# A change to a kernel

A Trainium2 kernel in raw Bass. Each change is traced through the code before it is run; then its result is given, and at the end why.

## The inputs

From the reference program:

~~~python
kernel_name = 'mk_cond_resid_d4_seqx_r4_7bdc89'
~~~

The reference program's inputs, by name, type and shape:

~~~text
x: float32 [128, 64, 1024]
itok_B_8_3872: int32 [128]
itok_B_3_7: int32 [128]
itok_B_4_50: int32 [128]
itok_B_0_31: int32 [128]
L0_cond_log_dt: float32 [64]
L0_cond_C: float32 [64, 64, 2]
L0_cond_log_A_real: float32 [64, 64]
L0_cond_A_imag: float32 [64, 64]
L0_cond_D: float32 [64]
L1_cond_A: float32 [8, 1024, 16]
L1_cond_B: float32 [8, 16, 1024]
L2_cond_A: float32 [64, 1024, 16]
L2_cond_B: float32 [64, 16, 1024]
L3_cond_weights: float32 [32, 64, 64]
L3_cond_biases: float32 [32, 1, 64]
~~~

## The kernel

This version passes the check below. Parts that the changes do not touch are left out, as marked.

~~~python
from contextlib import ExitStack
import concourse.bass as bass
from concourse import mybir
F32 = mybir.dt.float32
F16 = mybir.dt.float16
I32 = mybir.dt.int32
U8 = mybir.dt.uint8
ALU = mybir.AluOpType
ACT = mybir.ActivationFunctionType
P = 128
B = 128
H = 64
L = 1024
J = L // P
N = 64
R = 16
N1, N2, NS = 8, 64, 32
Q = B // 2
G = 1 + N2 * R // P
TC = 32
KPAD = L + P
HALF, QUARTER = L // 2, L // 4
TW, DW = L - QUARTER, QUARTER + P
CH = H // 2
A_SCALE = 64.0
GROW = N1 * R * N2
U = 4
# ... lines 28 to 36 left out
def storage(nc, ctx):
    m = Storage()
    def sb(name, shape, dt):
        return ctx.enter_context(nc.sbuf_tensor(name, shape, dt))
    m.k_rows = nc.dram_tensor("k_rows", (H, 2, KPAD), F16).ap()
    m.d_rows = nc.dram_tensor("d_rows", (H, 2, L), F16).ap()
    m.x1_rows = nc.dram_tensor("x1_rows", (B, H, L), F32).ap()
    m.a_rows = nc.dram_tensor("a_rows", (2 * (N1 + N2) * R, L), F16).ap()
    m.g_rows = nc.dram_tensor("g_rows", (GROW + R, R), F32).ap()
    m.xt = sb("xt", [P, U, L], F32)
    m.toep = sb("toep", [P, U, 2, TW], F16)
    m.diff = sb("diff", [P, U, 2, 2, DW], F16)
    m.common = sb("common", [P, QUARTER], F32)
    m.xS = sb("xS", [P, 2, 2, P], F32)
    m.xSh = sb("xSh", [P, 2, 2, P], F16)
    m.xSl = sb("xSl", [P, 2, 2, P], F16)
    m.xTh = sb("xTh", [P, 2, J, P], F16)
    m.xTl = sb("xTl", [P, 2, J, P], F16)
    m.bt = sb("bt", [P, N1 + N2, 2, J, R], F16)
    m.iwh = sb("iwh", [P, Q, P], F16)
    m.iwl = sb("iwl", [P, Q, P], F16)
    m.g_pairs = sb("g_pairs", [64, Q, 2, R], F32)
    m.own = sb("own", [P, 2, H], F32)
    m.own_g = sb("own_g", [64, 2, R], F32)
    m.mask = sb("mask", [P, L], U8)
    m.ident = sb("ident", [P, P], F32)
    m.eye2 = sb("eye2", [P, H], F32)
    m.x1h = sb("x1h", [P, U, L], F16)
    m.x1l = sb("x1l", [P, U, L], F16)
    m.bsel = sb("bsel", [P, 2, 4, 2, J, R], F16)
    m.asel = sb("asel", [P, U, L], F16)
    m.outt = sb("outt", [P, 2, L], F32)
    m.ids = sb("ids", [P, 4, B], I32)
    m.sel_ids = sb("sel_ids", [1, Q, 2, 2], I32)
# ... lines 71 to 87 stand in the diff
    m.khl = sb("khl", [P, 2, CH * TC], F16)
    m.ps = ctx.enter_context(nc.psum_tensor("ps", [P, 8, 512], F32))
    def sem(name):
        return ctx.enter_context(nc.semaphore(name))
    m.x_loaded = [sem(f"x_loaded{u}") for u in range(XU)]
    m.toep_loaded = [sem(f"toep_loaded{u}") for u in range(U)]
    m.k_rest_stored = sem("k_rest_stored")
# ... lines 95 to 99 left out
    m.turned = m.ps[:, 0:2, :].rearrange("p s (j n) -> p (s j) n", n=P)
# ... lines 101 to 107 left out
def natural_b(m):
    return m.bsel[:].rearrange("p a b c d e -> p (a b c d e)").bitcast(F32)
def transposed_a(m):
    return m.asel[:, 0:2, :], m.asel[:, 2:4, :].rearrange("p s (j n) -> p s j n", j=J)
def by_adapter(turned):
    return turned.rearrange("p j (a r) -> p a j r", r=R)
def group_rows(m):
    return m.a_rows.rearrange("(s n) t -> n s t", s=2)
def load_toeplitz(m, sp, h, u):
    row = h * (2 * KPAD)
    sp.dma_start(m.toep[:, u, :, :], bass.AP(m.k_rows.tensor, row + QUARTER, [[1, P], [KPAD, 2], [1, TW]])).then_inc(m.toep_loaded[u], 16)
    sp.dma_start(m.diff[:, u, :, :, :],
                 bass.AP(m.d_rows.tensor, h * (2 * L), [[1, P], [HALF, 4], [1, DW]])).then_inc(m.toep_loaded[u], 16)
def turn_x(nc, m, u):
    for j in range(J):
        last = nc.tensor.transpose(m.turned[:, j, :], x_slot(m, u)[:, j * P:(j + 1) * P], m.ident[:])
# ... lines 124 to 127 left out
def low_x(nc, m, dve, h, u):
    V = nc.vector
    dve.wait_ge(m.xTh_ready, h + 1)
    V.tensor_tensor(m.xTl[:, u % 2, :, :], m.turned, m.xTh[:, u % 2, :, :], ALU.subtract).then_inc(m.xTl_ready, 1)
    both, high = m.xS[:, u % 2, :, :], m.xSh[:, u % 2, :, :]
    dve.wait_ge(m.second_copied, h + 1)
    V.tensor_tensor(both, m.turned[:, 0:2, :], both, ALU.add).then_inc(m.xS_step, 1)
    dve.wait_ge(m.xS_step, 2 * h + 1)
    V.tensor_copy(high, both).then_inc(m.xS_step, 1)
    dve.wait_ge(m.xS_step, 2 * h + 2)
    V.tensor_tensor(m.xSl[:, u % 2, :, :], both, high, ALU.subtract).then_inc(m.xS_ready, 1)
def load_x1(m, sp, p, u):
    sp.dma_start(m.xt[:, u, :], m.x1_rows.rearrange("b c t -> (b c) t")[bass.ds(p * P, P), :]).then_inc(m.x1_loaded[u], 16)
def setup_stage(nc, m, x, lens, id1, id2, id3, log_dt, C, log_A_real, A_imag, D, A1, B1, bias):
    ps, ident = m.ps, m.ident
    V, S, PE = nc.vector, nc.scalar, nc.tensor
    with ExitStack() as ctx:
        def sb(name, shape, dt):
            return ctx.enter_context(nc.sbuf_tensor(name, shape, dt))
        def sem(name):
            return ctx.enter_context(nc.semaphore(name))
# ... lines 149 to 182 left out
        at, a1c = transposed_a(m)
# ... lines 184 to 216 left out
        with nc.Block() as block:
            @block.sync
            def _(sp):
# ... lines 220 to 229 left out
                for n, v in enumerate((lens, id1, id2, id3)):
                    sp.dma_start(m.ids[:, n, :], v.rearrange("(o b) -> o b", o=1).broadcast_to([P, B])).then_inc(ids_loaded, 16)
# ... lines 232 to 236 left out
                sp.dma_start(m.g_rows[GROW:GROW + R, :], ident[0:R, 0:R]).then_inc(m.g_stored, 16)
# ... lines 238 to 254 left out
            def _(gp):
# ... lines 256 to 267 left out
                for dst, s in ((decay_v, 0), (decay_u, 1)):
                    gp.tensor_tensor(over_h(dst), par[:, 0, :].unsqueeze(2).broadcast_to([P, H, TC]),
                                     step[:, s, :].unsqueeze(1).broadcast_to([P, H, TC]), ALU.mult).then_inc(products, 1)
# ... lines 271 to 274 left out
            def _(act):
# ... lines 276 to 279 left out
                S.activation(m.bt[:, 0:N1, 0, :, :], by_adapter(blocks(2)), ACT.Copy).then_inc(b_high, 1)
                act.wait_ge(a_turned, 1)
                S.activation(at[:, 0, :].rearrange("p (t k) -> p t k", k=J),
                             blocks(4).rearrange("p k t -> p t k"), ACT.Copy, scale=A_SCALE).then_inc(a_high, 1)
# ... lines 284 to 301 left out
                S.activation(a1c[:, 0, :, :], blocks(2), ACT.Copy, scale=A_SCALE).then_inc(a1_high, 1)
            @block.tensor
            def _(pe):
# ... lines 305 to 341 left out
            def _(dve):
# ... lines 343 to 385 left out
                V.tensor_tensor(t(9), t(6), t(8), ALU.subtract).then_inc(angle_ready, 1)
# ... lines 387 to 416 left out
                dve.sem_inc(packed_ready, 1)
                dve.wait_ge(packed_turned, 1)
                V.tensor_copy(par[:], ps[:, 7, 0:4 * H].rearrange("p (n h) -> p n h", n=4)).then_inc(par_ready, 1)
# ... lines 420 to 425 left out
                V.scalar_tensor_tensor(turns_u, cos_u, MAGIC, turns_u, ALU.subtract, ALU.subtract).then_inc(turns_u_ready, 1)
# ... lines 427 to 437 left out
                for half in range(2):
                    hs = slice(half * H // 2, (half + 1) * H // 2)
                    cut = slice(half * H // 2 * TC, (half + 1) * H // 2 * TC)
# ... lines 441 to 454 left out
                    dve.sem_inc(uv_ready, 1)
                def complete_k(q):
# ... lines 457 to 459 left out
                    V.tensor_tensor(k0, k0, k0add[rows, :], ALU.add).then_inc(k_ready, 1)
                def k_low(q):
                    rows = slice(64 * q, 64 * q + 64)
                    dve.wait_ge(k_high, q + 1)
                    V.tensor_tensor(khl[rows, 1, :], k_out[rows, :], khl[rows, 0, :], ALU.subtract).then_inc(khl_ready, 1)
                complete_k(0)
                dve.wait_ge(b_high, 1)
                V.tensor_tensor(m.bt[:, 0:N1, 1, :, :], by_adapter(blocks(2)), m.bt[:, 0:N1, 0, :, :], ALU.subtract).then_inc(b_low, 1)
# ... lines 468 to 471 left out
                V.scalar_tensor_tensor(at[:, 1, :].rearrange("p (t k) -> p t k", k=J), turned, A_SCALE,
                                       at[:, 0, :].rearrange("p (t k) -> p t k", k=J), ALU.mult, ALU.subtract).then_inc(a_low, 1)
# ... lines 474 to 477 left out
                V.scalar_tensor_tensor(a1c[:, 1, :, :], blocks(2), A_SCALE, a1c[:, 0, :, :], ALU.mult, ALU.subtract).then_inc(a1_low, 1)
                dve.wait_ge(ids_loaded, 80)
                step_of(V.tensor_copy(idf[:], m.ids[:]))
# ... lines 481 to 488 left out
                link(V.tensor_copy(m.bias_t[:], ps[:, 4, 0:Q]))
                dve.wait_ge(a1_low, 1)
                dve.wait_ge(b_low, 1)
def channel_stage(nc, m, x, W, A2, B2):
    ps, ident = m.ps, m.ident
    V, S, PE, GP = nc.vector, nc.scalar, nc.tensor, nc.gpsimd
    TURNS = H // XU
    GROUPED = (G - 1) // 2
    PAIR_TURNS = Q // U
    with ExitStack() as ctx:
        def sem(name):
            return ctx.enter_context(nc.semaphore(name))
        tmp = ctx.enter_context(nc.sbuf_tensor("tmp", [P, 2, Q], F32))
        cols = ctx.enter_context(nc.sbuf_tensor("row_cols", [P, 10], F32))
        row_step, rows_ready = sem("row_step"), sem("rows_ready")
        x1_stored = [sem(f"x1_stored{u}") for u in range(XU)]
        low_done = sem("low_done")
        conv_done = sem("conv_done")
# ... lines 507 to 517 stand in the diff
        w_low = sem("w_low")
        g_kept = sem("g_kept")
        b_loaded, a_loaded, a_ordered = sem("b_loaded"), sem("a_loaded"), sem("a_ordered")
        b_turned, a_turned = sem("b_turned"), sem("a_turned")
        b_high, b_low, a_high, a_low = sem("b_high"), sem("b_low"), sem("a_high"), sem("a_low")
        g_done = sem("g_done")
        g_out_ready = sem("g_out_ready")
        nat_b = natural_b(m)
        nat_a = m.outt[:, 0, :]
        by_k = m.outt[:, 1, :]
        at, a1c = transposed_a(m)
        g_out = m.g_out[:]
        conv_low = ps[:, 4, :]
        def conv_high(h2):
            return ps[:, 5 + h2, :]
        conv_common = ps[:, 7, 0:QUARTER]
        group_turned = ps[:, 2:4, :].rearrange("p s (j n) -> p (s j) n", n=P)
        group_g = ps[:, 2, 0:P]
        def turns(eng, body):
            body(0, first=True)
            with eng.Fori(1, GROUPED) as i:
                body(i, group=True, next_group=True)
            body(GROUPED, group=True)
            with eng.Fori(GROUPED + 1, TURNS - 1) as i:
                body(i)
            body(TURNS - 1, last=True)
        with nc.Block() as block:
            @block.sync
            def _(sp):
                def load_x(h, u):
                    sp.dma_start(x_slot(m, u), x[:, bass.ds(h, 1), :].rearrange("b o t -> b (o t)")).then_inc(m.x_loaded[u], 16)
                def body(i, first=False, last=False, group=False, next_group=False):
                    if first:
                        for h in range(3, XU - 1):
                            load_x(h, h)
                    for u in range(XU):
                        h = i * XU + u
                        if not (last and u > U):
                            if not (first and u == 0):
                                sp.wait_ge(conv_done, h)
                            load_toeplitz(m, sp, h + 3, (u + 3) % U)
                        if first and u == 0:
                            load_group(1)
                        if group and u % U == 2:
                            g = 2 * i - 1 + u // U
                            if next_group or u < U:
                                sp.wait_ge(b_turned, g)
                                sp.wait_ge(a_ordered, g)
                                load_group(g + 1)
                        if not (last and u):
                            v = (u + XU - 1) % XU
                            if not (first and u == 0):
                                sp.wait_ge(x1_stored[v], 16 * (i + (1 if u else 0)))
                            load_x(h + XU - 1, v)
                        if first and u == U - 1:
                            sp.wait_ge(m.k_rest_stored, 64)
                        if group and u % U == U - 1:
                            g = 2 * i - 1 + u // U
                            sp.wait_ge(g_out_ready, g + 1)
                            rows = m.g_rows[0:GROW, :].rearrange("(n a) r -> n a r", n=P)
                            sp.dma_start(rows[:, bass.ds((g - 1) * 8, 8), :], g_out.rearrange("p (a r) -> p a r", r=R)).then_inc(m.g_stored, 16)
                            sp.dma_start(group_rows(m)[bass.ds(g * P, P), :, :], at).then_inc(m.a_stored, 16)
                def load_group(g):
                    sp.dma_start(nat_b, B2.rearrange("a r t -> (a r) t")[bass.ds((g - 1) * P, P), :]).then_inc(b_loaded, 16)
                    sp.dma_start(nat_a.rearrange("p (a n) -> p a n", a=8),
                                 A2.rearrange("a (p k) r -> p a (k r)", k=J)[:, bass.ds((g - 1) * 8, 8), :]).then_inc(a_loaded, 16)
                turns(sp, body)
                sp.wait_ge(m.a_stored, 16 * G)
                for u in range(XU):
                    sp.wait_ge(x1_stored[u], 16 * (TURNS + (1 if u == XU - 1 else 0)))
                for p in range(3):
                    load_x1(m, sp, p, p)
# ... lines 590 to 649 stand in the diff
                    act.wait_ge(low_ready, h + 1)
                    act.wait_ge(x1_ready, h + 1)
                    act.dma_start(m.x1_rows[:, bass.ds(h, 1), :].rearrange("b o t -> b (o t)"), x_slot(m, u)).then_inc(x1_stored[u], 16)
                def body(i, first=False, last=False, group=False, next_group=False):
                    for u in range(XU):
                        h = i * XU + u
                        g = 2 * i - 1 + u // U
                        if not (first and u == 0):
                            act.wait_ge(m.xT_done, h + 1)
                            if not (first and u < 2):
                                act.wait_ge(conv_done, h - 1)
                            high_x(nc, m, u)
                        if not (first and u < 2):
                            store_x1(h - 2, (u - 2) % XU)
                        if group and u % U == 0:
                            act.wait_ge(a_loaded, 16 * g)
                            S.activation(by_k.rearrange("p (k a r) -> p k a r", k=J, a=8),
                                         nat_a.rearrange("p (a k r) -> p k a r", a=8, k=J), ACT.Copy).then_inc(a_ordered, 1)
                        if group and u % U == 1:
                            act.wait_ge(b_turned, g)
                            S.activation(m.bt[:, bass.ds(g * 8, 8), 0, :, :], by_adapter(group_turned), ACT.Copy).then_inc(b_high, 1)
                        if group and u % U == 2:
                            act.wait_ge(a_turned, g)
                            act.wait_ge(m.a_stored, 16 * g)
                            S.activation(at[:, 0, :].rearrange("p (t k) -> p t k", k=J),
                                         group_turned.rearrange("p k t -> p t k"), ACT.Copy, scale=A_SCALE).then_inc(a_high, 1)
                        if group and u % U == 3:
                            act.wait_ge(g_done, g)
                            act.wait_ge(m.g_stored, 16 * g)
                            S.activation(g_out, group_g, ACT.Copy, scale=1 / A_SCALE).then_inc(g_out_ready, 1)
                act.sem_inc(g_out_ready, 1)
                turns(act, body)
                store_x1(H - 2, XU - 2)
                for half, ready in enumerate((low_ready, x1_ready)):
                    act.wait_ge(ready, H)
                    cut = slice(half * HALF, (half + 1) * HALF)
                    act.dma_start(m.x1_rows[:, H - 1, cut], x_slot(m, XU - 1)[:, cut]).then_inc(x1_stored[XU - 1], 16)
            @block.vector
            def _(dve):
                def selection_rows():
# ... lines 690 to 733 left out
                    dve.sem_inc(rows_ready, 1)
                def body(i, first=False, last=False, group=False, next_group=False):
                    for u in range(XU):
                        h = i * XU + u
                        g = 2 * i - 1 + u // U
                        xt = x_slot(m, u)
                        if not (last and u == XU - 1):
                            low_x(nc, m, dve, h + 1, u + 1)
                        dve.wait_ge(low_done, h + 1)
                        dve.sem_inc(held, 1)
                        V.copy_predicated(xt[:, 0:HALF], m.mask[:, 0:HALF], conv_low[:, ::-1]).then_inc(low_ready, 1)
                        dve.wait_ge(conv_done, h + 1)
                        V.tensor_copy(m.common[:], conv_common).then_inc(common_added, 1)
                        dve.wait_ge(common_added, 2 * h + 1)
                        high = conv_high(u % 2)
                        V.tensor_tensor(high.rearrange("p (q n) -> p q n", q=2), high.rearrange("p (q n) -> p q n", q=2),
                                        m.common[:].unsqueeze(1).broadcast_to([P, 2, QUARTER]), ALU.add).then_inc(common_added, 1)
                        dve.wait_ge(common_added, 2 * h + 2)
                        dve.sem_inc(held, 1)
                        V.copy_predicated(xt[:, HALF:L], m.mask[:, HALF:L], high[:, ::-1]).then_inc(x1_ready, 1)
                        if group and u % U == 0:
                            dve.wait_ge(b_high, g)
                            cut = bass.ds(g * 8, 8)
                            V.tensor_tensor(m.bt[:, cut, 1, :, :], by_adapter(group_turned), m.bt[:, cut, 0, :, :], ALU.subtract).then_inc(b_low, 1)
                        if group and u % U == 1:
                            dve.wait_ge(a_high, g)
                            V.scalar_tensor_tensor(at[:, 1, :].rearrange("p (t k) -> p t k", k=J), group_turned.rearrange("p k t -> p t k"), A_SCALE,
                                                   at[:, 0, :].rearrange("p (t k) -> p t k", k=J), ALU.mult, ALU.subtract).then_inc(a_low, 1)
# ... lines 762 to 764 left out
            def _(pe):
# ... lines 766 to 770 left out
                def convolve(i, u, early):
# ... lines 772 to 790 left out
                    high = conv_high(u % 2)
# ... lines 792 to 811 left out
                def turn_a(g):
                    pe.wait_ge(a_ordered, g)
                    pe.wait_ge(b_low, g)
                    for k in range(J):
                        last = PE.transpose(group_turned[:, k, :], by_k[:, k * P:(k + 1) * P], ident[:])
                    last.then_inc(a_turned, 1)
                def join(g):
                    pe.wait_ge(a_low, g)
                    for j in range(J):
                        for k, (a, b) in enumerate(((0, 0), (0, 1), (1, 0))):
                            last = PE.matmul(group_g, a1c[:, a, j, :], m.bt[:, bass.ds(g * 8, 8), b, j, :],
                                             start=(j == 0 and k == 0), stop=(j == J - 1 and k == 2))
                    last.then_inc(g_done, 1)
                def body(i, first=False, last=False, group=False, next_group=False):
                    for u in range(XU):
                        if not (last and u == XU - 1):
                            turn(i, u + 1)
                        convolve(i, u, first and u < 2)
                        if group and u % U < 3:
                            (turn_b, turn_a, join)[u % U](2 * i - 1 + u // U)
                turns(pe, body)
def pair_stage(nc, m, out):
    ps, ident = m.ps, m.ident
    V, S, PE, GP = nc.vector, nc.scalar, nc.tensor, nc.gpsimd
    TURNS = Q // U
    with ExitStack() as ctx:
        def sem(name):
            return ctx.enter_context(nc.semaphore(name))
# ... lines 840 to 846 stand in the diff
        turned_done, z_done, qt_done, mq_done, o_done = (sem(n) for n in ("turned_done", "z_done", "qt_done", "mq_done", "o_done"))
        x1Th_ready, x1Tl_ready = sem("x1Th_ready"), sem("x1Tl_ready")
        x1h_ready, x1l_ready = sem("x1h_ready"), sem("x1l_ready")
        zh_ready, zl_ready, qt_ready, qh_ready, ql_ready = (sem(n) for n in ("zh_ready", "zl_ready", "qt_ready", "qh_ready", "ql_ready"))
# ... lines 851 to 857 stand in the diff
            body(0, True, False)
            with eng.Fori(1, TURNS - 1) as i:
                body(i, False, False)
            body(TURNS - 1, False, True)
        with nc.Block() as block:
            @block.sync
            def _(sp):
                def store(p, u):
                    sp.wait_ge(out_ready, p + 1)
                    sp.dma_start(out_dst[bass.ds(p * P, P), :], m.outt[:, u % 2, :]).then_inc(out_stored[u % 2], 16)
                def body(i, first, last):
                    for u in range(U):
                        p = i * U + u
                        if not (last and u):
                            if not (first and u == 0):
                                sp.wait_ge(x1l_ready, p)
                            load_x1(m, sp, p + 3, (u + 3) % U)
                        if not (first and u < 2):
                            store(p - 2, u)
                turns(sp, body)
                store(Q - 2, 0)
                store(Q - 1, 1)
                for u in range(2):
# ... lines 881 to 911 stand in the diff
                    act.wait_ge(turned_done, p + 1)
                    if u >= 2:
                        act.wait_ge(z_done, p - 1)
                    S.activation(m.xTh[:, u % 2, :, :], psT, ACT.Copy).then_inc(x1Th_ready, 1)
                def high(p, u, count):
                    act.wait_ge(m.x1_loaded[u % U], count)
                    S.activation(m.x1h[:, u % U, :], m.xt[:, u % U, :], ACT.Copy).then_inc(x1h_ready, 1)
                def body(i, first, last):
                    for u in range(U):
                        p = i * U + u
                        if not (first and u < 2):
                            act.wait_ge(o_done, p - 1)
                            if not (first and u < 4):
                                act.wait_ge(out_stored[u % 2], 16 * (2 * i + u // 2 - 1))
                            S.activation(m.outt[:, u % 2, :], ps[:, 2 + 2 * (u % 2):4 + 2 * (u % 2), :].rearrange("p s n -> p (s n)"),
                                         ACT.Identity, bias=m.bias_t[:, bass.ds(p - 2, 1)]).then_inc(out_ready, 1)
                        if not (first and u == 0):
                            high_q(p - 1, u - 1)
                        if not (last and u == 3):
                            high_turned(p + 1, (u + 1 if first else 2 + (u + 1) % 2))
                            high(p + 1, u + 1, 16 * (i + 1 + (u + 1) // U))
                def high_q(p, u):
                    act.wait_ge(mq_done, p + 1)
                    S.activation(m.qh[:, u % 2, :], psM, ACT.Copy).then_inc(qh_ready, 1)
                high_turned(0, 0)
                high(0, 0, 16)
                turns(act, body)
                high_q(Q - 1, 1)
                for u in range(2):
                    act.wait_ge(o_done, Q - 1 + u)
                    act.wait_ge(out_stored[u], 16 * (Q // 2 - 1))
                    S.activation(m.outt[:, u, :], ps[:, 2 + 2 * u:4 + 2 * u, :].rearrange("p s n -> p (s n)"),
                                 ACT.Identity, bias=m.bias_t[:, Q - 2 + u:Q - 1 + u]).then_inc(out_ready, 1)
            @block.vector
            def _(dve):
# ... lines 947 to 976 stand in the diff
                            V.tensor_copy(m.qt[rows, part], psQ[rows, part]).then_inc(qt_ready, 1)
# ... lines 978 to 988 stand in the diff
            def _(pe):
                def turn(p, u, count):
                    pe.wait_ge(m.x1_loaded[u % U], count)
                    for j in range(J):
                        last = PE.transpose(psT[:, j, :], m.xt[:, u % U, j * P:(j + 1) * P], ident[:])
                    last.then_inc(turned_done, 1)
                def mix(p, u, bank, early):
# ... lines 996 to 999 left out
                    o = ps[:, 2 + 2 * (u % 2) + bank, :]
                    cut = slice(bank * 512, bank * 512 + 512)
                    for k, (w, xp) in enumerate(((m.iwh, m.x1h), (m.iwh, m.x1l), (m.iwl, m.x1h))):
                        PE.matmul(o, w[:, bass.ds(p, 1), :].rearrange("p o d -> p (o d)"), xp[:, u, cut], start=(k == 0), stop=False)
                def turn_q(p, u):
                    pe.wait_ge(qt_ready, 2 * p + 2)
                    pe.wait_ge(m_selected, 2 * p + 2)
                    PE.matmul(psM, m.mp[:, u % 2, :, :].rearrange("p c n -> p (c n)"), m.qt[:], start=True, stop=True).then_inc(mq_done, 1)
                def add_adapters(p, u, count):
                    pe.wait_ge(ql_ready, p + 1)
                    pe.wait_ge(a_gathered[u], count)
                    for bank in range(2):
# ... lines 1012 to 1018 stand in the diff
                        p = i * U + u
                        has_prev = not (first and u == 0)
                        pu = (u - 1) % U
                        pe.wait_ge(x1Tl_ready, p + 1)
                        if not (last and u == 3):
                            turn(p + 1, u + 1, 16 * (i + 1 + (u + 1) // U))
                        if has_prev:
                            turn_q(p - 1, pu)
                        pe.wait_ge(b_selected, 4 * p + 4)
                        for j in range(J):
                            for k, (xT, b) in enumerate(((m.xTh, 0), (m.xTh, 1), (m.xTl, 0))):
                                done = PE.matmul(psZ, xT[:, u % 2, j, :], m.bsel[:, u % 2, :, b, j, :],
                                                 start=(j == 0 and k == 0), stop=(j == J - 1 and k == 2))
                        done.then_inc(z_done, 1)
                        if has_prev:
                            mix(p - 1, pu, 0, first and u < 3)
                            mix(p - 1, pu, 1, False)
                        pe.wait_ge(zl_ready, p + 1)
                        if has_prev:
                            pe.wait_ge(ql_ready, p)
                        for k, (z, w) in enumerate(((m.zh, m.iwh), (m.zh, m.iwl), (m.zl, m.iwh))):
                            done = PE.matmul(psQ, z[:], w[:, bass.ds(p, 1), :].rearrange("p o d -> p (o d)"), start=(k == 0), stop=(k == 2))
                        done.then_inc(qt_done, 1)
                        if has_prev:
                            add_adapters(p - 1, pu, 16 * (i + 1) if u else 16 * i)
                turn(0, 0, 16)
                turns(pe, body)
                turn_q(Q - 1, 3)
# ... lines 1047 to 1072 left out
~~~

## The check

Each version is built for the chip and then run in the instruction-level simulator with its race detector on. The run must end, and the outputs must be finite and agree with the reference within bounds. A version can fail by a data race, a semaphore race, a deadlock, NaN or inf, wrong values, a read of memory that it has not written, or a refusal by the build. The simulator fills memory that was never written with NaN and refuses most reads of bytes that still belong to an earlier tile.

## Change 1, to the kernel above

~~~diff
--- before.py
+++ after.py
@@ -71,17 +71,16 @@
     m.idx_a = sb("idx_a", [P, Q], I32)
     m.idx_g = sb("idx_g", [P, Q], I32)
     m.idx_w = sb("idx_w", [P, Q], I32)
-    m.idx_now = sb("idx_now", [P, U, 2], I32)
     m.bias_t = sb("bias_t", [P, Q], F32)
-    m.zh = sb("zh", [P, 64], F16)
-    m.zl = sb("zl", [P, 64], F16)
-    m.qt = sb("qt", [64, P], F32)
-    m.mp = sb("mp", [64, 2, 2, 64], F32)
+    m.zh = sb("zh", [P, P], F16)
+    m.zl = sb("zl", [P, P], F16)
+    m.qt = sb("qt", [P, P], F32)
+    m.mp = sb("mp", [P, 2, 2, 64], F32)
     m.qh = sb("qh", [P, 2, P], F16)
-    m.ql = sb("ql", [64, 2, P], F16)
-    m.wnow = sb("wnow", [P, U, H], F32)
-    m.wboth = sb("wboth", [P, 2, P], F32)
-    m.gnow = sb("gnow", [64, U, R], F32)
+    m.ql = sb("ql", [P, 2, P], F16)
+    m.wnow = sb("wnow", [P, 2 * U, H], F32)
+    m.wboth = sb("wboth", [P, U, P], F32)
+    m.gnow = sb("gnow", [64, 2 * U, R], F32)
     m.idf = sb("idf", [P, 4, B], F32)
     m.g_out = sb("g_out", [P, P], F32)
     m.colf = sb("colf", [P, 4], F32)
@@ -507,11 +506,10 @@
         common_added = sem("common_added")
         low_ready = sem("low_ready")
         x1_ready = sem("x1_ready")
-        idx_copied = sem("idx_copied")
         held = sem("held")
         held_gather = sem("held_gather")
-        w_gathered = [sem(f"w_gathered{u}") for u in range(U)]
-        g_gathered = [sem(f"g_gathered{u}") for u in range(U)]
+        w_gathered = [sem(f"w_gathered{u}") for u in range(2 * U)]
+        g_gathered = [sem(f"g_gathered{u}") for u in range(2 * U)]
         w_both = sem("w_both")
         w_plus = sem("w_plus")
         w_high = sem("w_high")
@@ -590,60 +588,55 @@
             @block.gpsimd
             def _(gp):
                 w_src = W.rearrange("s c d -> (s c) d")
-                def gather_w(q, v):
-                    GP.tensor_copy(m.idx_now[:, v, 0:1], m.idx_w[:, bass.ds(q, 1)]).then_inc(idx_copied, 1)
-                    gp.wait_ge(idx_copied, q + 1)
+                def gather_w(q):
+                    v = q % (2 * U)
                     gp.sem_inc(held_gather, 1)
                     gp.indirect_dma_start(m.wnow[:, v, :], None, w_src,
-                                          bass.IndirectOffsetOnAxis(ap=m.idx_now[:, v, 0:1], axis=0)).then_inc(w_gathered[v], 16)
-                def keep_w(i, first=False, last=False):
-                    for u in range(U):
-                        q = i * U + u
-                        if not (last and u):
-                            if not (first and u == 0):
-                                gp.wait_ge(w_both, q)
-                            gather_w(q + 3, (u + 3) % U)
-                        gp.wait_ge(w_gathered[u], 16 * (i + 1))
-                        GP.tensor_tensor(m.wnow[:, u, :], m.wnow[:, u, :], m.eye2[:], ALU.add).then_inc(w_plus, 1)
-                        gp.wait_ge(w_plus, q + 1)
-                        both = m.wboth[:, u % 2, :]
-                        GP.tensor_tensor(both.rearrange("p (b d) -> p b d", b=2), m.wnow[:, u:u + 1, :].broadcast_to([P, 2, H]),
-                                         m.own[:], ALU.mult).then_inc(w_both, 1)
-                        gp.wait_ge(w_both, q + 1)
-                        high = m.iwh[:, bass.ds(q, 1), :].rearrange("p o d -> p (o d)")
-                        GP.tensor_copy(high, both).then_inc(w_high, 1)
-                        gp.wait_ge(w_high, q + 1)
-                        GP.tensor_tensor(m.iwl[:, bass.ds(q, 1), :].rearrange("p o d -> p (o d)"), both, high,
-                                         ALU.subtract).then_inc(w_low, 1)
-                def gather_g(q, v):
-                    GP.tensor_copy(m.idx_now[:, v, 1:2], m.idx_g[:, bass.ds(q, 1)]).then_inc(idx_copied, 1)
-                    gp.wait_ge(idx_copied, Q + q + 1)
+                                          bass.IndirectOffsetOnAxis(ap=m.idx_w[:, q:q + 1], axis=0)).then_inc(w_gathered[v], 16)
+                def keep_w(k):
+                    slots = slice(U * (k % 2), U * (k % 2) + U)
+                    pairs = slice(U * k, U * k + U)
+                    for v in range(U * (k % 2), U * (k % 2) + U):
+                        gp.wait_ge(w_gathered[v], 16 * (k // 2 + 1))
+                    GP.tensor_tensor(m.wnow[:, slots, :], m.wnow[:, slots, :],
+                                     m.eye2[:].unsqueeze(1).broadcast_to([P, U, H]), ALU.add).then_inc(w_plus, 1)
+                    gp.wait_ge(w_plus, k + 1)
+                    if k:
+                        gp.wait_ge(w_low, k)
+                    GP.tensor_tensor(m.wboth[:].rearrange("p q (b d) -> p q b d", b=2),
+                                     m.wnow[:, slots, :].unsqueeze(2).broadcast_to([P, U, 2, H]),
+                                     m.own[:].unsqueeze(1).broadcast_to([P, U, 2, H]), ALU.mult).then_inc(w_both, 1)
+                    gp.wait_ge(w_both, k + 1)
+                    GP.tensor_copy(m.iwh[:, pairs, :], m.wboth[:]).then_inc(w_high, 1)
+                    gp.wait_ge(w_high, k + 1)
+                    GP.tensor_tensor(m.iwl[:, pairs, :], m.wboth[:], m.iwh[:, pairs, :], ALU.subtract).then_inc(w_low, 1)
+                def gather_g(q):
+                    v = q % (2 * U)
                     gp.sem_inc(held_gather, 1)
                     gp.indirect_dma_start(m.gnow[:, v, :], None, m.g_rows,
-                                          bass.IndirectOffsetOnAxis(ap=m.idx_now[0:64, v, 1:2], axis=0)).then_inc(g_gathered[v], 16)
-                def keep_g(i, first=False, last=False):
-                    for u in range(U):
-                        q = i * U + u
-                        if not (last and u):
-                            if not (first and u == 0):
-                                gp.wait_ge(g_kept, q)
-                            gather_g(q + 3, (u + 3) % U)
-                        gp.wait_ge(g_gathered[u], 16 * (i + 1))
-                        GP.tensor_tensor(m.g_pairs[:, bass.ds(q, 1), :, :].rearrange("p o b r -> p (o b) r"),
-                                         m.gnow[:, u:u + 1, :].broadcast_to([64, 2, R]), m.own_g[:], ALU.mult).then_inc(g_kept, 1)
-                def all_pairs(gather, keep):
-                    for q in range(3):
-                        gather(q, q)
-                    keep(0, first=True)
-                    with gp.Fori(1, PAIR_TURNS - 1) as i:
-                        keep(i)
-                    keep(PAIR_TURNS - 1, last=True)
+                                          bass.IndirectOffsetOnAxis(ap=m.idx_g[0:64, q:q + 1], axis=0)).then_inc(g_gathered[v], 16)
+                def keep_g(k):
+                    slots = slice(U * (k % 2), U * (k % 2) + U)
+                    for v in range(U * (k % 2), U * (k % 2) + U):
+                        gp.wait_ge(g_gathered[v], 16 * (k // 2 + 1))
+                    GP.tensor_tensor(m.g_pairs[:, U * k:U * k + U, :, :], m.gnow[:, slots, :].unsqueeze(2).broadcast_to([64, U, 2, R]),
+                                     m.own_g[:].unsqueeze(1).broadcast_to([64, U, 2, R]), ALU.mult).then_inc(g_kept, 1)
+                def all_pairs(gather, keep, read):
+                    for q in range(U):
+                        gather(q)
+                    for k in range(PAIR_TURNS):
+                        if k < PAIR_TURNS - 1:
+                            if k:
+                                gp.wait_ge(read, k)
+                            for q in range(U * (k + 1), U * (k + 2)):
+                                gather(q)
+                        keep(k)
                 gp.wait_ge(rows_ready, 1)
-                all_pairs(gather_w, keep_w)
+                all_pairs(gather_w, keep_w, w_both)
                 gp.wait_ge(m.g_stored, 16 * G)
-                all_pairs(gather_g, keep_g)
-                gp.wait_ge(w_low, Q)
-                gp.wait_ge(g_kept, Q)
+                all_pairs(gather_g, keep_g, g_kept)
+                gp.wait_ge(w_low, PAIR_TURNS)
+                gp.wait_ge(g_kept, PAIR_TURNS)
             @block.scalar
             def _(act):
                 def store_x1(h, u):
@@ -840,7 +833,6 @@
         a_gathered = [sem(f"a_gathered{u}") for u in range(U)]
         out_stored = [sem(f"out_stored{u}") for u in range(2)]
         cleared = sem("cleared")
-        a_idx = sem("a_idx")
         held_gather = sem("held_gather")
         b_selected = sem("b_selected")
         m_selected = sem("m_selected")
@@ -851,7 +843,7 @@
         out_ready = sem("out_ready")
         psT = ps[:, 0:2, :].rearrange("p s (j n) -> p (s j) n", n=P)
         psZ = ps[:, 6, 0:64]
-        psQ = ps[0:64, 7, 0:P]
+        psQ = ps[:, 7, 0:P]
         psM = ps[:, 7, P:2 * P]
         out_dst = out.rearrange("b c t -> (b c) t")
         def turns(eng, body):
@@ -881,31 +873,51 @@
                     sp.wait_ge(out_stored[u], 16 * (Q // 2))
             @block.gpsimd
             def _(gp):
+                def load_ids(p):
+                    _, ids = nc.values_load_multi_w_load_instructions(
+                        m.sel_ids[:].rearrange("o q b l -> o (q b l)")[:, 4 * p:4 * p + 4 * U],
+                        engines=(mybir.EngineType.Pool,), min_val=0, max_val=N2 - 1,
+                        skip_runtime_bounds_check_because="an adapter's number is below the count of its table's adapters")
+                    return ids
+                def select(ids, u):
+                    for n in range(4):
+                        table = m.bt[:, N1:, :, :, :] if n % 2 else m.bt[:, 0:N2, :, :, :]
+                        GP.tensor_copy(m.bsel[:, u % 2, n, :, :, :].rearrange("p s j r -> p (s j r)"),
+                                       table[:, bass.ds(ids[n], 1), :, :, :].rearrange("p o s j r -> p (o s j r)")).then_inc(b_selected, 1)
+                def gather_a(p):
+                    gp.sem_inc(held_gather, 1)
+                    gp.indirect_dma_start(m.asel[:, p % U, :], None, m.a_rows,
+                                          bass.IndirectOffsetOnAxis(ap=m.idx_a[:, p:p + 1], axis=0)).then_inc(a_gathered[p % U], 16)
+                ids = load_ids(0)
+                select(ids[0:4], 0)
+                for p in range(U):
+                    gather_a(p)
                 GP.memset(m.qt[:], 0.0).then_inc(cleared, 1)
                 GP.memset(m.mp[:], 0.0).then_inc(cleared, 1)
-                gp.wait_ge(cleared, 2)
+                GP.memset(m.zh[:], 0.0).then_inc(cleared, 1)
+                GP.memset(m.zl[:], 0.0).then_inc(cleared, 1)
+                gp.wait_ge(cleared, 4)
                 for slot in range(2):
                     for copy in range(2):
                         for b in range(2):
                             GP.tensor_copy(m.mp[32 * b:32 * b + 32, slot, copy, 32 * b:32 * b + R],
                                            ident[32 * b:32 * b + 32, 32 * b:32 * b + R]).then_inc(cleared, 1)
-                gp.wait_ge(cleared, 10)
-                def body(i, first, last):
-                    for u in range(U):
-                        p = i * U + u
-                        if not first:
-                            gp.wait_ge(o_done, p - U + 1)
-                        GP.tensor_copy(m.idx_now[:, u, 0:1], m.idx_a[:, bass.ds(p, 1)]).then_inc(a_idx, 1)
-                        gp.wait_ge(a_idx, p + 1)
-                        gp.sem_inc(held_gather, 1)
-                        gp.indirect_dma_start(m.asel[:, u, :], None, m.a_rows,
-                                              bass.IndirectOffsetOnAxis(ap=m.idx_now[:, u, 0:1], axis=0)).then_inc(a_gathered[u], 16)
-                        if not (first and u < 2):
-                            gp.wait_ge(mq_done, p - 1)
-                        for copy in range(2):
-                            GP.tensor_copy(m.mp[:, u % 2, copy, :].rearrange("p (b l r) -> p b l r", b=2, l=2)[:, :, 1, :],
-                                           m.g_pairs[:, bass.ds(p, 1), :, :].rearrange("p o b r -> p (o b) r")).then_inc(m_selected, 1)
-                turns(gp, body)
+                gp.wait_ge(cleared, 12)
+                for p in range(Q):
+                    if p + 1 < Q:
+                        if (p + 1) % U == 0:
+                            ids = load_ids(p + 1)
+                        if p:
+                            gp.wait_ge(z_done, p)
+                        select(ids[4 * ((p + 1) % U):4 * ((p + 1) % U) + 4], p + 1)
+                    if p >= 2:
+                        gp.wait_ge(mq_done, p - 1)
+                    for copy in range(2):
+                        GP.tensor_copy(m.mp[0:64, p % 2, copy, :].rearrange("p (b l r) -> p b l r", b=2, l=2)[:, :, 1, :],
+                                       m.g_pairs[:, p, :, :]).then_inc(m_selected, 1)
+                    if 1 <= p <= Q - U:
+                        gp.wait_ge(o_done, p)
+                        gather_a(p + U - 1)
             @block.scalar
             def _(act):
                 def high_turned(p, u):
@@ -947,30 +959,15 @@
                 def low_turned(p, u):
                     dve.wait_ge(x1Th_ready, p + 1)
                     V.tensor_tensor(m.xTl[:, u % 2, :, :], psT, m.xTh[:, u % 2, :, :], ALU.subtract).then_inc(x1Tl_ready, 1)
-                def load_ids(p, pairs):
-                    _, ids = nc.values_load_multi_w_load_instructions(
-                        m.sel_ids[:].rearrange("o q b l -> o (q b l)")[:, bass.ds(4 * p, 4 * pairs)],
-                        engines=(mybir.EngineType.DVE,), min_val=0, max_val=N2 - 1,
-                        skip_runtime_bounds_check_because="an adapter's number is below the count of its table's adapters")
-                    return ids
-                def select(ids, u):
-                    for n in range(4):
-                        table = m.bt[:, N1:, :, :, :] if n % 2 else m.bt[:, 0:N2, :, :, :]
-                        V.tensor_copy(m.bsel[:, u % 2, n, :, :, :].rearrange("p s j r -> p (s j r)"),
-                                      table[:, bass.ds(ids[n], 1), :, :, :].rearrange("p o s j r -> p (o s j r)")).then_inc(b_selected, 1)
                 def body(i, first, last):
                     for u in range(U):
                         p = i * U + u
                         dve.wait_ge(z_done, p + 1)
-                        V.tensor_scalar(m.zh[:], psZ, 1 / A_SCALE, None, ALU.mult).then_inc(zh_ready, 1)
+                        V.tensor_scalar(m.zh[:, 0:64], psZ, 1 / A_SCALE, None, ALU.mult).then_inc(zh_ready, 1)
                         dve.wait_ge(zh_ready, p + 1)
-                        V.scalar_tensor_tensor(m.zl[:], psZ, 1 / A_SCALE, m.zh[:], ALU.mult, ALU.subtract).then_inc(zl_ready, 1)
+                        V.scalar_tensor_tensor(m.zl[:, 0:64], psZ, 1 / A_SCALE, m.zh[:, 0:64], ALU.mult, ALU.subtract).then_inc(zl_ready, 1)
                         if not (last and u == 3):
                             low_turned(p + 1, u + 1)
-                        if u == 0:
-                            ids = load_ids(p + 2, 2 if last else U)
-                        if not (last and u >= 2):
-                            select(ids[4 * u:4 * u + 4], u)
                         dve.wait_ge(qt_done, p + 1)
                         for b in range(2):
                             rows, part = slice(32 * b, 32 * b + 32), slice(64 * b, 64 * b + 64)
@@ -978,11 +975,8 @@
                         dve.wait_ge(x1h_ready, p + 1)
                         V.tensor_tensor(m.x1l[:, u, :], m.xt[:, u, :], m.x1h[:, u, :], ALU.subtract).then_inc(x1l_ready, 1)
                         dve.wait_ge(qh_ready, p + 1)
-                        V.tensor_tensor(m.ql[:, u % 2, :], psM[0:64, :], m.qh[0:64, u % 2, :], ALU.subtract).then_inc(ql_ready, 1)
-                dve.wait_ge(cleared, 10)
-                ids = load_ids(0, 2)
-                for p in range(2):
-                    select(ids[4 * p:4 * p + 4], p)
+                        V.tensor_tensor(m.ql[:, u % 2, :], psM, m.qh[:, u % 2, :], ALU.subtract).then_inc(ql_ready, 1)
+                dve.wait_ge(cleared, 12)
                 low_turned(0, 0)
                 turns(dve, body)
             @block.tensor
@@ -1012,7 +1006,7 @@
                         o = ps[:, 2 + 2 * (u % 2) + bank, :]
                         cut = slice(bank * 512, bank * 512 + 512)
                         PE.matmul(o, m.qh[:, u % 2, :], m.asel[:, u, cut], start=False, stop=False)
-                        last = PE.matmul(o, m.ql[:, u % 2, :], m.asel[0:64, u, cut], start=False, stop=True)
+                        last = PE.matmul(o, m.ql[:, u % 2, :], m.asel[:, u, cut], start=False, stop=True)
                     last.then_inc(o_done, 1)
                 def body(i, first, last):
                     for u in range(U):
~~~

### Trace

1. The hunks, in order.
 - Storage: `idx_now` goes. `zh`/`zl` become [P,P], `qt` [P,P], `mp` [P,2,2,64], `ql` [P,2,P]. `wnow` and `gnow` get 8 slots, `wboth` 4.
 - Channel semaphores: `idx_copied` goes; `w_gathered` and `g_gathered` become 8 each.
 - Channel Pool program: unrolled, groups of four pairs, `keep_w(k)` and `keep_g(k)` for k = 0..15.
 - Pair semaphores: `a_idx` goes; `psQ` becomes all 128 partitions of bank 7, columns 0:128.
 - Pair Pool program: takes over `load_ids` and `select`, clears four tiles, and unrolls 64 pairs.
 - Vector: loses `load_ids`/`select`; writes `zh[:, 0:64]`, `zl[:, 0:64]` and 128 rows of `ql`; waits `cleared` 12.
 - PE: the last matmul of `add_adapters` uses all 128 rows of `asel`.

2. Space. `wnow` +1024 B, `wboth` +1024, `gnow` +256, `zh`/`zl` +256, `idx_now` -32: about 2.5 KB net. The other widened tiles keep their bytes per partition. The setup allocations and parts of storage are left out, so the total cannot be formed. Semaphores rise by six over the two stages together, though the full count cannot be formed either.

3. Channel gathers. Does any slot get overwritten while still read? Before the loop, q = 0..3 fill slots 0..3. At k=0, q = 4..7 fill slots 4..7 with no wait; those are fresh. At k=1, `gp.wait_ge(read, k)` is `w_both` >= 1, then q = 8..11 refill slots 0..3. The `w_both` instruction of k=0 is the last reader of those slots and comes after its `w_plus`. At k=14, `w_both` >= 14 releases slots 4..7 (read by k=13) for q = 60..63. At k=15 no gather is issued. The slot is closed by that wait.

4. Gather counts. `keep_w(k)` waits `16 * (k // 2 + 1)` on slots of half k%2: k=0 and 1 want 16, k=2 and 3 want 32, k=15 wants 128. Slot 4 receives q = 4, 12, ..., 60, eight gathers, 128. Each slot's second gather is issued only after its first count was waited for, so at most one DMA is in flight per semaphore, as the Trainium skill's DMA page demands.

5. `wboth` reuse. `if k: gp.wait_ge(w_low, k)` holds the next write until the low subtraction of k-1 has read it; `w_high` of k-1 was waited for earlier. Within k, plus, both, high and low are chained by k+1 counts. `iwh` and `iwl` slices 4k..4k+3 are disjoint. Final `w_low` and `g_kept` are 16 = `PAIR_TURNS`.

6. Operands. `wboth` is viewed as [P,4,2,64], `wnow` unsqueezed at dim 2 to the same, `own` at dim 1 to the same: a partition dim and three free dims. The g form is [64,4,2,16]. Both are SBUF, legal for GpSimd. The gather indices are now direct columns such as `m.idx_w[:, q:q + 1]` with a Python q, and `rows_ready` is still awaited. The code that writes the index tables is left out, but the removed copies read the same columns after the same wait. `gather_g` still waits `m.g_stored` at 16*G.

7. Pair gathers. Pairs 0..3 fill `asel` slots 0..3 at the start. The earlier occupant, `at` and `a1c`, was last sent to DRAM under `a_stored` 16*G, which SP awaits in the preceding block. At p=1, `o_done` >= 1 releases slot 0 for pair 4; at p=60, `o_done` >= 60 says pair 59 is done, and pair 63 takes slot 3. PE asks 16 for pairs 0..3 and 32 for 4..7. Each semaphore again has one DMA in flight.

8. `bsel` now comes from Pool. Pair 0 is selected up front, pair 1 at p=0 without a wait into the other slot, pair 2 at p=1 after `z_done` >= 1. That is z of pair 0, the last reader of slot 0. At p=62, pair 63 waits `z_done` >= 62, pair 61, same slot. PE waits `4 * p + 4`, and four copies per pair arrive on one in-order queue that splits work by partition; the count 4p+4 can only be reached when pair p is complete, since completions total exactly that through p. Reads of `bt` cross no partition.

9. Ids. `load_ids` covers columns 0:16, then for p+1 = 4 columns 16:32, for 60 columns 240:256, inside 64*4. For p+1 = 5 the slice is ids[4:8]. One question remains: sixteen unrolled loads of sixteen values, 256 on Pool, against 8+16+16+8 traced before on Vector. Whether registers return when `ids` is rebound depends on the builder; the printed lines do not show it and the Trainium skill does not say. It stays a risk, not a finding.

10. Clears. Four memsets give `cleared` 4, then eight identity copies give 12, waited by Pool and Vector. `zh` is written in columns 0:64 only after that, and PE reads all of `zh` and `zl` after `zl_ready`, so columns 64:128 are zero and ordered. Rows 64:128 of `qt` and `mp` are zero too. `mp` selections write rows 0:64, columns 16:32 and 48:64; identity blocks occupy 0:16 and 32:48.

11. `mp` reuse. For p >= 2, `mq_done` >= p-1 means the matmul of pair p-2, same slot, is complete. `g_pairs[:, p, :, :]` is [64,2,16], matching the destination.

12. Matmuls. `psQ` takes `zh` [128,128] as stationary: 128 output rows, rows 64:128 zero and unread. `psM` is `mp` [128,128] against `qt` [128,128]; the extra K adds 0*0. Does the wider `psQ` disturb `psM` in bank 7? A start clears the bits of the whole bank in the quadrants written, and `psM` already spanned all four. Neither group is open while the other runs: `turn_q(p-1)` is one start/stop matmul before z, the three `psQ` matmuls are consecutive, and they wait `ql_ready` >= p, after ACT's `qh` and Vector's `ql` have read `psM`. `turn_q(p)` waits for the `qt_ready` counts. No bank conflict opens.

13. Values. `mp` has two copies, so rows 64:128 of `psM` repeat q. `qh` already met all 128 rows of `asel`. `ql` on 128 rows, psM minus qh, adds the low residual times the low half of A: a smaller term included, closer to the exact product. Rows 64:128 of `ql` are written by Vector before `ql_ready`.

14. Cycle check at p. Pool's `o_done` >= p needs PE body p: z(p) needs `b_selected` 4p+4, given at p-1; `turn_q(p-1)` needs `m_selected` 2p, given at p-1; the adapter gather for p-1 is long issued. The wait stands after Pool's own select of p+1, so PE body p+1 also starts. For p=63, no select or gather; m_selected of 63 feeds the final `turn_q`. No loop of waits.

15. Weighing: every hazard traced closes. The riskiest new access is Pool's `bsel` write, closed by `gp.wait_ge(z_done, p)`; the open item is the Pool register supply. The forecast is a pass.

Verdict before the run: it passes the check (chance of passing: 77 in 100).

### Result

The version failed with a data race.

~~~text
RaceCondition: Serialization hazard (Pool instruction with Q7 core 2 reading SBUF partitions 32-47 then Pool instruction with Q7 core 0 reading SBUF partitions 32-47): the earlier instruction completes at semaphore $219 >= 16 and engine Pool has only waited for $219 >= 0 when the current instruction issues; two Q7 cores both reading, or both writing, the same 16 SBUF partitions at the same time can corrupt data and hang the Pool engine (seen on trn2 hardware). Make the Pool engine wait for the earlier instruction's completion before it issues the current one.
Earlier instruction:
I-6356 :  PL DMACopy out=[dt.float16@asel_set:[[4096, 128], [1, 1024]]] in=[dt.float16@a_rows_set:[[1024, 2304], [1, 1024]], dt.int32@idx_a_set:[[64, 128], [1, 1]], R[Pool_last_index_6354]] queue=qPoolDynamic mode=Copy oob_is_err=True cce_op=AluOpType.bypass single_packet=False ant_dge_precooked=False  update:S[a_gathered0]+=16
Current instruction:
I-6375 :  PL TensorCopy out=[dt.float32@mp_set+8224:[[256, 32], [1, 16]]] in=[dt.float32@ident_set+4128:[[128, 32], [1, 16]]]  update:S[cleared]++1
~~~

## Trying a fix

`I-6356` is `gather_a(0)`: its 128-partition read of `idx_a` puts Q7 core 2 on partitions 32-47 and ends at `a_gathered0` ($219) >= 16. Pool has waited for none of that. `I-6375` is the identity copy with slot 0, copy 0, b=1: `mp` offset 8224 is 32*256+32 and `ident` offset 4128 is 32*128+32. Both start at partition 32, so core 0 reads 32-47. The wait for `cleared` 4 covers the memsets, not the asynchronous gather. The change set this off by issuing `gather_a(p)` before the clears; formerly `cleared` 10 stood before every gather. All four early gathers share the slip. Repair can use either completed gathers before the copies, or the copies completed first. The latter reuses the printed wait for `cleared` 12 and keeps four gathers in flight.

~~~diff
--- before.py
+++ after.py
@@ -889,8 +889,4 @@
                     gp.indirect_dma_start(m.asel[:, p % U, :], None, m.a_rows,
                                           bass.IndirectOffsetOnAxis(ap=m.idx_a[:, p:p + 1], axis=0)).then_inc(a_gathered[p % U], 16)
-                ids = load_ids(0)
-                select(ids[0:4], 0)
-                for p in range(U):
-                    gather_a(p)
                 GP.memset(m.qt[:], 0.0).then_inc(cleared, 1)
                 GP.memset(m.mp[:], 0.0).then_inc(cleared, 1)
@@ -904,4 +900,8 @@
                                            ident[32 * b:32 * b + 32, 32 * b:32 * b + R]).then_inc(cleared, 1)
                 gp.wait_ge(cleared, 12)
+                ids = load_ids(0)
+                select(ids[0:4], 0)
+                for p in range(U):
+                    gather_a(p)
                 for p in range(Q):
                     if p + 1 < Q:
~~~

All eight identity copies finish before the first `select` or gather, and every later printed Pool operand in this stage starts at partition 0, so its cores keep their own partitions. No count changes: `cleared` still reaches 12 and needs nothing from PE, so the move adds no cycle. The build and the channel stage already got through. What remains is a fault later in the unrolled pair stage, which the first one may have hidden; its traced waits look sound. Chance of passing: 87 in 100.

The patched version passed the check.

The run confirms that the copies, once complete before the first gather, leave no clash the check reports; it was not run on a chip. This cures the fault and keeps the change, giving up the overlap of the early gathers and `select` with the clears. Moving `select` was not tested alone, so its need is unproven. "`cleared` 10 stood before every gather" holds for this stage alone: the channel gathers came earlier.

## Why change 1 failed

The rule that decides the case: Pool counts its Q7 cores from the start partition of the operand, and two cores must not both read, or both write, the same 16 partitions at once, even in different tensors. The message states the hazard; the Trainium skill's GPSIMD page gives the split of 16 partitions per core. Before the change, `gp.wait_ge(cleared, 10)` stood between the identity copies and the first gather of this stage.

The hazard is real on trn2. Whether this schedule would be harmed is unclear and not run: the GPSIMD page has a core finish its share of one instruction before starting the next, so finished memsets may imply that the index read is over, but that is an inference for a gather.

The trace in hindsight. Step 10 missed the hazard, though its counts are right. It counted "Four memsets give `cleared` 4, then eight identity copies give 12" and checked who writes and reads the cleared tiles. Step 7 set the gathers "at the start" and checked `asel` slots and counts. Neither compared the Pool neighbours' start partitions. Step 15 then called Pool's `bsel` write the riskiest new access and forecast a pass, while the gather's index read was the access left open.

The printed lines showed them: `ap=m.idx_a[:, p:p + 1]` starts at 0, `ident[32 * b:32 * b + 32, ...]` starts at 32 for b=1, and no Pool wait names `a_gathered`. Seeing the hazard needs the rule that cores are counted from the operand's start partition.

Step 8's "Reads of `bt` cross no partition" looked at data dependence and left core assignment out. Step 9's register worry did not materialise: the patched version keeps those loads and passes. The numbers of steps 2 and 4 hold. Step 7 misstates one ground: of `at` and `a1c`, the printed stores under `a_stored` in the channel stage send only `at`, while PE reads `a1c` in `join`, whose end `g_done` signals. Its conclusion about the slots is not affected.

To carry over. When Pool work is reordered, compare the start partitions of instructions that may overlap, index reads of a gather included: if different Q7 cores would both read, or both write, the same 16 partitions, Pool must wait for the earlier one's completion before it issues the later one, even if the tensors differ.
